# A change to a kernel

A Trainium2 kernel in raw Bass. Each change is traced through the code before it is run; then its result is given, and at the end why.

## The inputs

From the reference program:

~~~python
kernel_name = 'mk_seq_preln_d1_jaxref_r8_d4a0fb'
~~~

The reference program's inputs, by name, type and shape:

~~~text
L0_attn_x: float32 [2, 1024, 128]
L0_attn_Wq: float32 [512, 128]
L0_attn_Wk: float32 [512, 128]
L0_attn_Wv: float32 [1024, 128]
L0_attn_Wg: float32 [1024, 128]
L0_attn_Wo: float32 [128, 1024]
L0_attn_gn_weight: float32 [1024]
L0_attn_gn_bias: float32 [1024]
L0_ffn_centroids: float32 [8, 128]
L0_ffn_ln_g: float32 [8, 128]
L0_ffn_ln_b: float32 [8, 128]
L0_ffn_W1: float32 [8, 128, 512]
L0_ffn_b1: float32 [8, 512]
L0_ffn_W2: float32 [8, 512, 128]
L0_ffn_b2: float32 [8, 128]
~~~

## The kernel

This version passes the check below. Parts that the changes do not touch are left out, as marked.

~~~python
from contextlib import ExitStack
import numpy as np
import concourse.bass as bass
from concourse import mybir
F32 = mybir.dt.float32
F32R = mybir.dt.float32r
I32 = mybir.dt.int32
U32 = mybir.dt.uint32
ALU = mybir.AluOpType
ACT = mybir.ActivationFunctionType
AX = mybir.AxisListType
ds = bass.ds
P = 128
B, T, HID = 2, 1024, 128
H, D, V = 8, 64, 128
NC = T // P
HP = H // 2
E, F = 8, 512
FC = F // P
EPS = 1e-5
# ... lines 21 to 23 left out
RING = 4
LOADS = 8
ROW = 2 * HID + 8
# ... lines 27 to 38 left out
C_MASK = _col(P)
# ... lines 40 to 46 left out
C_ONES = _col(P)
# ... lines 48 to 76 left out
def preln_retention_moe_kernel(nc, x_in, wqkvg_in, wo_in, gn_in, cen_in, lng_in, lnb_in,
                               w1_in, b1_in, w2_in, b2_in, const_in, out):
    ctx = ExitStack()
    with ctx:
        def sb(name, shape, dt=F32):
            return ctx.enter_context(nc.sbuf_tensor(name, shape, dt))
        def sem(name):
            return ctx.enter_context(nc.semaphore(name))
        bucket = nc.dram_tensor("bucket", (ROWS, ROW), F32, kind="Internal").ap()
        cst = sb("cst", [P, C_ALL])
        x_all = sb("x_all", [P, B, NC, HID])
# ... lines 88 to 108 left out
        prob = sb("prob", [P, B, 2, 512])
# ... lines 110 to 113 left out
        x2 = sb("x2", [P, B, HID])
        z2 = sb("z2", [P, B, HID])
        x2T = sb("x2T", [P, B, P])
        rows = sb("rows", [P, B, ROW])
# ... lines 118 to 124 left out
        st_z = small[:, 112:124].rearrange("p (g s) -> p g s", g=B)
        var_z, mean_z, rs_z, rs2_z, pool_z, nb_z = [small[:, 124 + 2 * k:126 + 2 * k] for k in range(6)]
        tmp_z = [small[:, 136 + 2 * k:138 + 2 * k] for k in range(3)]
        eps_x = small[:, 142:158]
        st_u = sb("st_u", [P, B, H, 6])
        ve_u, rs_u, mean_u, nb_u = [small[:, 158 + 16 * k:174 + 16 * k].rearrange("p (b h) -> p b h", b=B) for k in range(4)]
        tmp_u = [small[:, 222 + 8 * k:230 + 8 * k] for k in range(3)]
        bankA, bankB, bankC, bankD = [ctx.enter_context(nc.psum_tensor(f"bank{c}", [P, 512], F32)) for c in "ABCD"]
        ring = [bankA, bankD, bankB, bankC]
        bankU = [[ctx.enter_context(nc.psum_tensor(f"bankU{b}{par}", [P, 512], F32)) for par in range(2)] for b in range(B)]
        route = sb("route", [P, 128])
        best, first = [route[:, 2 * k:2 * k + 2] for k in range(2)]
        eq, chosen, before, placed = [route[:, 16 + 16 * k:32 + 16 * k].rearrange("p (b e) -> p b e", b=B) for k in range(4)]
        ntile, tile_end, zero8 = [route[0:1, 80 + 8 * k:88 + 8 * k] for k in range(3)]
        to_row = sb("to_row", [P, B], U32)
# ... lines 140 to 161 left out
        mask_t = cst[:, C_MASK].unsqueeze(1).broadcast_to([P, HP, P])
# ... lines 163 to 174 left out
        wo_in_sem = sem("wo_in_sem")
        w1_in_sem = sem("w1_in_sem")
        w2_in_sem = sem("w2_in_sem")
        b_in = [sem("b1_in_sem"), sem("b2_in_sem")]
        w_hi_done, w_lo_done = sem("w_hi_done"), sem("w_lo_done")
        x_var, x_rstd, x_nb = sem("x_var"), sem("x_rstd"), sem("x_nb")
        xn_done = sem("xn_done")
        xT_mm, xT_hi_done, xT_lo_done = sem("xT_mm"), sem("xT_hi_done"), sem("xT_lo_done")
        g_mm, sg_done = sem("g_mm"), sem("sg_done")
        qk_mm, rot_mul, rot_add = sem("qk_mm"), sem("rot_mul"), sem("rot_add")
        v_mm, v_low_done, v_high_done = sem("v_mm"), sem("v_low_done"), sem("v_high_done")
# ... lines 186 to 191 stand in the diff
        z_var, z_rstd, z_nb, z2_done, rn_done, rs_done = (sem(n) for n in ("z_var", "z_rstd", "z_nb", "z2_done", "rn_done", "rs_done"))
        cen_mm, cen_done = sem("cen_mm"), sem("cen_done")
        x2T_mm, x2T_done, lg_mm, lg_done = sem("x2T_mm"), sem("x2T_done"), sem("lg_mm"), sem("lg_done")
        filled = sem("filled")
        fill_in = [sem(f"fill_in{n}") for n in range(NC)]
        pay_out = [sem(f"pay_out{b}") for b in range(B)]
        dve = sem("dve_chain")
        pool_init, pool_chain = sem("pool_init"), sem("pool_chain")
        chosen_done, rank_mm, rank_read, to_row_done, id_done = (
            sem(n) for n in ("chosen_done", "rank_mm", "rank_read", "to_row_done", "id_done"))
        plan_done = sem("plan_done")
# ... lines 203 to 257 left out
        def _(pool):
            chain = {"base": 0, "n": 0}
            def link(ins):
                chain["n"] += 1
                ins.then_inc(pool_chain, 1)
                pool.wait_ge(pool_chain, chain["base"] + chain["n"])
# ... lines 264 to 269 left out
            def rstd(out_ap, in_ap):
                return pool.tensor_tensor(out_ap, in_ap, half_row[:, 0:in_ap.shape[1]], ALU.pow)
            def rstd_heads(n, b):
                pool.wait_ge(u_var, 2 * n + b + 1)
                link(rstd(rs_u[:, b, :], ve_u[:, b, :]))
                pool.tensor_tensor(nb_u[:, b, :], mean_u[:, b, :], rs_u[:, b, :], ALU.mult).then_inc(u_rstd, 1)
            def rotate(n, i):
                pool.wait_ge(rot_mul, 4 * n + i + 1)
                pool.tensor_tensor(rotated(n, i), rotated(n, i), rot_sin[:, i % 2, :], ALU.add).then_inc(rot_add, 1)
            def gate(n, j):
                pool.wait_ge(za_done, 4 * n + j + 1)
                y = yT[:, 2 * j:2 * j + 2, :].rearrange("p h n -> p (h n)")
                pool.tensor_tensor(y, y, sg[:, ds(n % 2, 1), 2 * j:2 * j + 2, :].rearrange("p a h n -> p (a h n)"),
                                   ALU.mult).then_inc(y_done, 1)
            def name_rows(n):
                pool.tensor_copy(rows[:, :, 2 * HID:2 * HID + 1].rearrange("p b c -> p (b c)").bitcast(U32),
                                 cst[:, C_TOK][:, ds(n * B, B)]).then_inc(id_done, 1)
            def rows_ready(n):
                pool.wait_ge(to_row_done, n + 1)
                pool.wait_ge(rn_done, n + 1)
                pool.wait_ge(rs_done, n + 1)
                pool.wait_ge(id_done, n + 1)
            def to_bucket():
                for b in range(B):
# ... lines 294 to 336 stand in the diff
                pool.tensor_tensor(nb_x[:, c], mean_x[:, c], rs_x[:, c], ALU.mult).then_inc(x_nb, 1)
            rstd_x(0, slice(0, 2 * B))
# ... lines 339 to 362 stand in the diff
                pool.indirect_dma_start(out=out.rearrange("b t d -> (b t) d"), in_=eout[:, k % RING, :], in_offset=None,
                                        out_offset=bass.IndirectOffsetOnAxis(
                                            ap=erow[:, k % LOADS, 2 * HID:2 * HID + 1].bitcast(U32), axis=0),
                                        bounds_check=last_token, oob_is_err=False).then_inc(e_out[k % RING], 16)
            for j in range(RING):
                pool.wait_ge(e_out[j], 16 * len(range(j, SLOTS, RING)))
        @block.scalar
        def _(act):
            def normalise_x(n):
# ... lines 372 to 375 left out
                for b in range(B):
                    a = act.activation(xn[:, b, :], x_all[:, b, ds(n, 1), :].rearrange("p a d -> p (a d)"), ACT.Identity,
                                       scale=rs_x[:, ds(n * B + b, 1)], bias=nb_x[:, ds(n * B + b, 1)])
                a.then_inc(xn_done, 1)
# ... lines 380 to 391 stand in the diff
                    if prev2:
                        act.wait_ge(y_done, 4 * n - 7 + j)
                    act.activation(sg[:, ds(n % 2, 1), 2 * j:2 * j + 2, :].rearrange("p a h n -> p (a h n)"),
                                   ring[j][:, :], ACT.Silu).then_inc(sg_done, 1)
            def weigh_heads(n, j):
                act.wait_ge(zT_mm, 4 * n + 1 + j)
                for h in (2 * j, 2 * j + 1):
                    a = act.activation(yT[:, h, :], bankU[j // 2][j % 2][:, (h % 2) * 256:(h % 2) * 256 + 256], ACT.Identity,
                                       scale=gn[:, 0, h:h + 1], bias=gn[:, 1, h:h + 1])
                a.then_inc(za_done, 1)
            def copy_x2(n, bank):
                act.wait_ge(x2T_mm, n + 1)
                act.activation(x2T[:, :, :].rearrange("p b t -> p (b t)"), bank[:, 0:B * P], ACT.Copy).then_inc(x2T_done, 1)
            def copy_logits(n, bank):
                act.wait_ge(lg_mm, n + 1)
                act.activation(logit[:, :, :].rearrange("p b e -> p (b e)"), bank[:, 256:256 + B * E], ACT.Copy).then_inc(lg_done, 1)
            def copy_v(n, i, done):
                act.wait_ge(v_mm, 4 * n + i + 1)
                act.activation(v_sb[:, i // 2, 512 * (i % 2):512 * (i % 2) + 512], ring[i][:, :], ACT.Copy).then_inc(done, 1)
            def copy_qk(n):
# ... lines 412 to 445 stand in the diff
                if i == 0:
                    normalise_x(0)
                elif i == 1:
                    x_high(0)
            normalise_x(1)
            open_gate(0, False)
            for i in range(4):
                copy_v(0, i, v_low_done if i < 2 else v_high_done)
            x_high(1)
# ... lines 455 to 467 stand in the diff
            def fetch_weights(k):
                j = k % RING
                e = act.value_load(expert_i[0:1, k:k + 1], min_val=0, max_val=E - 1)
                act.activation(w1_cur[:, j % 2, :], w1[:, ds(e * F, F)], ACT.Copy)
                act.activation(b1_cur[:, j, :], b1[:, ds(e * FC, FC)], ACT.Copy).then_inc(w1_done, 1)
# ... lines 473 to 482 left out
        def _(pe):
# ... lines 484 to 487 left out
            def x_turn(n):
                pe.wait_ge(xn_done, n + 1)
                for b in range(B):
                    mm = pe.transpose(bankU[0][1][:, b * P:(b + 1) * P], xn[:, b, :], ident)
                mm.then_inc(xT_mm, 1)
            def project_qk(n, free, values):
                pe.wait_ge(xT_lo_done, n + 1)
                for i in range(4):
                    pe.wait_ge(free, values[i])
                    s = slice(1024 + 512 * (i % 2), 1536 + 512 * (i % 2))
                    split3(ring[i][:, :], xT_hi[:, i // 2, :], xT_lo[:, i // 2, :], w_hi[:, s], w_lo[:, s]).then_inc(qk_mm, 1)
            def project_g(n, prev3):
                pe.wait_ge(xT_lo_done, n + 1)
                for j in range(4):
# ... lines 502 to 505 left out
                    for c in (2 * j, 2 * j + 1):
                        s = slice(c * P, (c + 1) * P)
                        mm = split3(ring[j][:, (c % 2) * 256:(c % 2) * 256 + 256], w_hi[:, s], w_lo[:, s],
                                    xT_hi[:, :, :].rearrange("p b t -> p (b t)"), xT_lo[:, :, :].rearrange("p b t -> p (b t)"))
                    mm.then_inc(g_mm, 1)
            def project_v(n, prev2, prev):
                for i in range(4):
                    if not prev:
                        pe.wait_ge(rot_mul, 4 * n + i + 1)
                    elif i == 0:
                        if prev2:
                            pe.wait_ge(x2_done, n - 1)
                        else:
                            pe.wait_ge(sg_done, 4 * n + 1)
                    elif i >= 2:
                        pe.wait_ge(st_done, 2 * n - 3 + i)
                    else:
                        pe.wait_ge(sg_done, 4 * n + 2)
                    s = slice(2048 + 512 * (i % 2), 2560 + 512 * (i % 2))
# ... lines 525 to 530 stand in the diff
                    if j == 1 and has_x:
                        pe.wait_ge(xT_lo_done, n + 3)
                    for h in (2 * j, 2 * j + 1):
                        for b in range(B):
                            c = (h % 2) * 256 + b * P
                            mm = pe.transpose(bankU[j // 2][j % 2][:, c:c + P], z[:, b, h * V:(h + 1) * V], ident)
                    mm.then_inc(zT_mm, 1)
            def turn_qk(n, odd):
                for i in range(4):
                    pe.wait_ge(rot_add, 4 * n + i + 1)
                    pe.wait_ge(v_low_done if i < 2 else v_high_done, 2 * n + i % 2 + 1)
                    for p in range(HP):
                        mm = pe.transpose(ring[i][:, p * P:(p + 1) * P], rotated_at(odd, i)[:, p * P:(p + 1) * P], ident)
                    mm.then_inc(qkT_mm, 1)
            def rank_tokens(n, bank):
                pe.wait_ge(chosen_done, n + 1)
                o = bank[:, 0:B * E]
                pe.matmul(o, cst[:, C_TRI], chosen.rearrange("p b e -> p (b e)"), start=True, stop=False)
                pe.matmul(o, cst[:, C_ONES], before.rearrange("p b e -> p (b e)"), start=False, stop=True).then_inc(rank_mm, 1)
            def scores(n, b):
                pe.wait_ge(qkT_done, 4 * n + 2 * b + 2)
                for h in range(H):
                    par, p = h % 2, h // 2
                    q = qkT[par * D:(par + 1) * D, 2 * b, p * P:(p + 1) * P]
                    k = qkT[par * D:(par + 1) * D, 2 * b + 1, p * P:(p + 1) * P]
                    mm = pe.matmul(ring[2 * b + par][:, p * P:(p + 1) * P], k, q, start=True, stop=True)
# ... lines 557 to 566 stand in the diff
                                       start=(h == 0), stop=(h == H - 1))
                return mm
            def project_out(n):
                pe.wait_ge(y_done, 4 * n + 4)
                for b in range(B):
                    for h in range(H):
                        mm = pe.matmul(bankA[:, b * HID:(b + 1) * HID], yT[:, h, b * P:(b + 1) * P], wo[:, h, :],
                                       start=(h == 0), stop=(h == H - 1))
                mm.then_inc(wo_mm, 1)
            def retain(n, b, prev):
                pe.wait_ge(sc_done, 4 * n + 2 * b + 2)
# ... lines 578 to 586 left out
                for p in range(HP):
                    for par in range(2):
                        h = 2 * p + par
                        mm = pe.matmul(bankU[b][par][:, p * V:(p + 1) * V], prob[:, b, par, p * P:(p + 1) * P],
                                       v_sb[:, b, h * V:(h + 1) * V], start=not prev, stop=True, skip_group_check=True)
                mm.then_inc(u_mm, 1)
            def update_state(n, b, odd):
                pe.wait_ge(sg_done, 4 * n + 7 + b)
                for h in range(H):
                    par, p = h % 2, h // 2
                    mm = pe.matmul([bankB, bankC][b][par * D:(par + 1) * D, p * V:(p + 1) * V],
                                   rotated_at(odd, 2 * b + 1)[:, h * D:(h + 1) * D], v_sb[:, b, h * V:(h + 1) * V], start=True, stop=True)
                mm.then_inc(st_mm, 1)
            def turn_x2(n, bank):
                pe.wait_ge(x2_done, n + 1)
                for b in range(B):
                    mm = pe.transpose(bank[:, b * P:(b + 1) * P], x2[:, b, :], ident)
                mm.then_inc(x2T_mm, 1)
            def logits(n, bank):
                pe.wait_ge(x2T_done, n + 1)
# ... lines 607 to 673 stand in the diff
            project_g(0, False)
            pe.wait_ge(w_lo_done, 2)
            project_qk(0, sg_done, [1, 2, 3, 4])
            pe.wait_ge(w_lo_done, 3)
# ... lines 678 to 696 stand in the diff
                mm = pe.matmul(bankC[:, 0:E], cst[:, C_ONES], a[:, B - 1, :], start=(i == 0), stop=(i == 1))
            mm.then_inc(totals_mm, 1)
            pe.wait_ge(rank_read, NC)
            def turn_rows(k):
# ... lines 701 to 703 left out
                pe.transpose([bankA, bankB][k % 2][:, 0:P], erow[:, k % LOADS, HID:2 * HID], ident).then_inc(ezT_mm, 1)
            def first_layer(k):
# ... lines 706 to 709 left out
                for c in range(FC):
                    mm = pe.matmul(bankU[0][k % 2][:, c * P:(c + 1) * P], w1_cur[:, k % 2, c * P:(c + 1) * P], exT[:, k % 2, :],
                                   start=True, stop=True)
                mm.then_inc(h_mm, 1)
            def second_layer(k):
# ... lines 715 to 720 left out
                for c in range(FC):
                    if last:
                        pe.wait_ge(hid_part, c + 1)
                    mm = pe.matmul(bankU[1][k % 2][:, 0:HID], hidT[:, k % 2, c, :], w2_cur[:, k % RING, c * HID:(c + 1) * HID],
# ... lines 725 to 736 left out
        def _(eng):
            chain = {"base": 0, "n": 0}
            def link(ins):
                chain["n"] += 1
                ins.then_inc(dve, 1)
                eng.wait_ge(dve, chain["base"] + chain["n"])
            def merge_stats(st, mean, tmp):
                eng.tensor_tensor(tmp[0], st[:, :, 1], st[:, :, 4], ALU.subtract)
                eng.tensor_tensor(tmp[1], st[:, :, 2], st[:, :, 5], ALU.add)
                link(eng.tensor_tensor(tmp[2], st[:, :, 1], st[:, :, 4], ALU.add))
                eng.tensor_scalar(mean, tmp[2], -0.5, None, ALU.mult)
                link(eng.tensor_tensor(tmp[0], tmp[0], tmp[0], ALU.mult))
                link(eng.scalar_tensor_tensor(out=tmp[1], in0=tmp[0], scalar=P / 4.0, in1=tmp[1], op0=ALU.mult, op1=ALU.add))
# ... lines 750 to 753 left out
            def rotate(n, i):
# ... lines 755 to 766 left out
                eng.tensor_tensor(rot_sin[:, i % 2, :].rearrange("p (h s d) -> p h s d", h=H, s=2), src[:, :, ::-1, :], sin,
                                  ALU.mult).then_inc(rot_mul, 1)
            def head_stats(n, b):
                eng.wait_ge(u_mm, 2 * n + b + 1)
                for h in range(H):
                    ins = eng.bn_stats(st_u[:, b, h, :], bankU[b][h % 2][:, (h // 2) * V:(h // 2 + 1) * V])
                link(ins)
                merge_stats(st_u[:, b, :, :], mean_u[:, b, :], tmp_u)
                eng.scalar_tensor_tensor(out=ve_u[:, b, :], in0=tmp_u[1], scalar=1.0 / V,
                                         in1=eps_t[:, ds(n, 1), :].rearrange("p a h -> p (a h)"),
                                         op0=ALU.mult, op1=ALU.add).then_inc(u_var, 1)
            def gate(n, j):
# ... lines 779 to 784 stand in the diff
                if has_prev:
                    ins = eng.tensor_tensor(state[:, b, :], bank[:, :], state[:, b, :], ALU.add)
                else:
                    ins = eng.tensor_copy(state[:, b, :], bank[:, :])
                ins.then_inc(st_done, 1)
            def copy_v(n, i):
                eng.wait_ge(v_mm, 4 * n + i + 1)
# ... lines 792 to 798 stand in the diff
                eng.wait_ge(rank_read, n + 1)
                with nc.allow_low_precision(reason="a sum of whole numbers below 2 ** 24, one of them not zero"):
                    eng.tensor_reduce(to_row[:, :], placed, AX.X, ALU.add).then_inc(to_row_done, 1)
            def choose(n):
                eng.wait_ge(lg_done, n + 1)
                link(eng.tensor_tensor(before[:, 0, :], before[:, 1, :], chosen[:, 1, :], ALU.add))
                link(eng.tensor_reduce(best, logit[:, :, :], AX.X, ALU.max))
                link(eng.tensor_tensor(eq, logit[:, :, :], per_token(best, E), ALU.is_ge))
                link(eng.tensor_tensor(eq, eq, cst[:, C_FIRST].unsqueeze(1).broadcast_to([P, B, E]), ALU.mult))
                link(eng.tensor_reduce(first, eq, AX.X, ALU.max))
# ... lines 809 to 876 stand in the diff
                    for b in range(B):
                        ins = eng.bn_stats(st_x[:, n * B + b, :], x_all[:, b, n, :])
                link(ins)
                c = slice(n0 * B, n1 * B)
                merge_stats(st_x[:, c, :], mean_x[:, c], [t[:, c] for t in tmp_x])
                eng.tensor_scalar(ve_x[:, c], tmp_x[1][:, c], 1.0 / P, EPS, ALU.mult, ALU.add).then_inc(x_var, 1)
# ... lines 883 to 892 left out
            eng.wait_ge(c_in[1], 16)
            eng.tensor_copy(before[:, 1, :], cst[:, C_BASE])
            for i in range(4):
                rotate(0, i)
# ... lines 897 to 919 stand in the diff
            link(eng.tensor_reduce(ntile, over, AX.X, ALU.add))
            link(eng.tensor_tensor_scan(tile_end, ntile, zero8, 0.0, ALU.add, ALU.add))
            link(eng.tensor_tensor(below, tile_end.unsqueeze(1).broadcast_to([1, SLOTS, E]),
                                   cst[0:1, C_SLOT].unsqueeze(2).broadcast_to([1, SLOTS, E]), ALU.is_le))
            eng.tensor_tensor(below2, below[:, :, 0:E - 1], ntile[:, 0:E - 1].unsqueeze(1).broadcast_to([1, SLOTS, E - 1]), ALU.mult)
# ... lines 925 to 941 left out
            def hidden(k):
# ... lines 943 to 946 left out
                for c in range(FC):
                    ins = eng.tensor_scalar(hidT[:, k % 2, c, :], bankU[0][k % 2][:, c * P:(c + 1) * P],
# ... lines 949 to 976 left out
    ins = {
        "x": c(a(L0_attn_x)),
        "wqkvg": c(np.concatenate([a(w) for w in (L0_attn_Wg, L0_attn_Wq, L0_attn_Wk, L0_attn_Wv)], 0).T),
        "wo": c(a(L0_attn_Wo).reshape(HID, H, V).transpose(2, 1, 0)),
        "gn": c(np.stack([a(L0_attn_gn_weight), a(L0_attn_gn_bias)]).reshape(2, H, V).transpose(2, 0, 1)),
        "cen": c(a(L0_ffn_centroids).T),
# ... lines 983 to 996 left out
~~~

## The check

Each version is built for the chip and then run in the instruction-level simulator with its race detector on. The run must end, and the outputs must be finite and agree with the reference within bounds. A version can fail by a data race, a semaphore race, a deadlock, NaN or inf, wrong values, a read of memory that it has not written, or a refusal by the build. The simulator fills memory that was never written with NaN and refuses most reads of bytes that still belong to an earlier tile.

## Change 1, to the kernel above

~~~diff
--- before.py
+++ after.py
@@ -186,6 +186,7 @@
         qkT_mm, qkT_done = sem("qkT_mm"), sem("qkT_done")
         sc_mm, sc_done = sem("sc_mm"), sem("sc_done")
         u_mm, u_var, u_rstd, z_done = sem("u_mm"), sem("u_var"), sem("u_rstd"), sem("z_done")
+        z_dve = sem("z_dve")
         st_mm, st_done = sem("st_mm"), sem("st_done")
         zT_mm, za_done, y_done, y_dve = sem("zT_mm"), sem("za_done"), sem("y_done"), sem("y_dve")
         wo_mm, x2_done = sem("wo_mm"), sem("x2_done")
@@ -294,43 +295,58 @@
                     pool.indirect_dma_start(out=bucket, in_=rows[:, b, :], in_offset=None,
                                             out_offset=bass.IndirectOffsetOnAxis(ap=to_row[:, b:b + 1], axis=0),
                                             bounds_check=last_row, oob_is_err=False).then_inc(pay_out[b], 16)
-            def step(n, prev2, prev, cur, next1, next2):
+            def rstd_tokens(n):
+                pool.wait_ge(z_var, n + 1)
+                rstd(rs_z, tmp_z[2]).then_inc(z_rstd, 1)
+                pool.wait_ge(z_rstd, 2 * n + 1)
+                link(pool.tensor_tensor(pool_z, rs_z, rs_z, ALU.mult))
+                link(pool.tensor_tensor(pool_z, pool_z, var_z, ALU.mult))
+                link(pool.tensor_tensor(pool_z, pool_z, eps_x[:, 0:B], ALU.add))
+                rstd(rs2_z, pool_z).then_inc(z_rstd, 1)
+            def add_rows(n, stored):
+                if stored:
+                    for b in range(B):
+                        pool.wait_ge(pay_out[b], 16 * n)
+                name_rows(n)
+                pool.wait_ge(z2_done, n + 1)
+                pool.tensor_tensor(rows[:, :, 0:HID], x2[:, :, :], z2[:, :, :], ALU.add).then_inc(rs_done, 1)
+            def step(n, prev2, prev):
                 if prev:
                     gate(n - 1, 0)
-                    if cur:
-                        gate(n - 1, 1)
-                if next1:
-                    for i in range(4):
-                        rotate(n + 1, i)
+                    gate(n - 1, 1)
+                for i in range(4):
+                    rotate(n + 1, i)
                 if prev:
                     gate(n - 1, 2)
-                if prev2 and (next1 or not cur):
-                    rows_ready(n - 2)
-                if prev and cur:
+                    if prev2:
+                        rows_ready(n - 2)
                     gate(n - 1, 3)
-                if prev2 and (next1 or not cur):
+                if prev2:
                     to_bucket()
-                if cur:
-                    rstd_heads(n, 0)
-                    if prev2 and not next1:
-                        rows_ready(n - 2)
-                    rstd_heads(n, 1)
-                if prev2 and cur and not next1:
-                    to_bucket()
-                if prev:
-                    pool.wait_ge(z_var, n)
-                    rstd(rs_z, tmp_z[2]).then_inc(z_rstd, 1)
-                    pool.wait_ge(z_rstd, 2 * n - 1)
-                    link(pool.tensor_tensor(pool_z, rs_z, rs_z, ALU.mult))
-                    link(pool.tensor_tensor(pool_z, pool_z, var_z, ALU.mult))
-                    link(pool.tensor_tensor(pool_z, pool_z, eps_x[:, 0:B], ALU.add))
-                    rstd(rs2_z, pool_z).then_inc(z_rstd, 1)
-                    if prev2:
-                        for b in range(B):
-                            pool.wait_ge(pay_out[b], 16 * n - 16)
-                    name_rows(n - 1)
-                    pool.wait_ge(z2_done, n)
-                    pool.tensor_tensor(rows[:, :, 0:HID], x2[:, :, :], z2[:, :, :], ALU.add).then_inc(rs_done, 1)
+                rstd_heads(n, 0)
+                rstd_heads(n, 1)
+                if prev:
+                    rstd_tokens(n - 1)
+                    add_rows(n - 1, prev2)
+            def last_step():
+                n = NC - 1
+                for j in range(4):
+                    gate(n - 1, j)
+                rstd_heads(n, 0)
+                rstd_heads(n, 1)
+                rows_ready(n - 2)
+                to_bucket()
+                rstd_tokens(n - 1)
+                add_rows(n - 1, True)
+                gate(n, 2)
+                pool.wait_ge(fill_in[n - 1], 16)
+                rows_ready(n - 1)
+                to_bucket()
+                rstd_tokens(n)
+                add_rows(n, True)
+                pool.wait_ge(fill_in[n], 32)
+                rows_ready(n)
+                to_bucket()
             def rstd_x(i, c):
                 pool.wait_ge(x_var, i + 1)
                 link(rstd(rs_x[:, c], ve_x[:, c]))
@@ -339,24 +355,19 @@
             for i in range(4):
                 rotate(0, i)
             rstd_x(1, slice(2 * B, NT))
-            step(0, False, False, True, True, True)
-            step(1, False, True, True, True, True)
+            step(0, False, False)
+            step(1, False, True)
             for n in range(NC - 2):
                 pool.wait_ge(fill_in[n], 16)
             links = 3 + 2
             base = chain["n"]
             with pool.Fori(2, NC - 2) as n:
                 chain.update(base=(n - 2) * links + base, n=0)
-                step(n, True, True, True, True, True)
+                step(n, True, True)
                 assert chain["n"] == links, chain["n"]
             chain.update(base=(NC - 4) * links + base, n=0)
-            step(NC - 2, True, True, True, True, False)
-            step(NC - 1, True, True, True, False, False)
-            pool.wait_ge(fill_in[NC - 2], 16)
-            step(NC, True, True, False, False, False)
-            pool.wait_ge(fill_in[NC - 1], 32)
-            rows_ready(NC - 1)
-            to_bucket()
+            step(NC - 2, True, True)
+            last_step()
             for k in range(SLOTS):
                 pool.wait_ge(eo_done, k + 1)
                 pool.wait_ge(e_in[k % LOADS], 16 * (k // LOADS + 1))
@@ -380,12 +391,12 @@
             def x_high(n):
                 act.wait_ge(xT_mm, n + 1)
                 act.activation(xT_hi[:, :, :].rearrange("p b t -> p (b t)"), bankU[0][1][:, 0:B * P], ACT.Copy).then_inc(xT_hi_done, 1)
-            def normalise_heads(n, b):
+            def normalise_heads(n, b, heads):
                 act.wait_ge(u_rstd, 2 * n + b + 1)
-                for h in range(H):
+                for h in heads:
                     a = act.activation(z[:, b, h * V:(h + 1) * V], bankU[b][h % 2][:, (h // 2) * V:(h // 2 + 1) * V], ACT.Identity,
                                        scale=rs_u[:, b, h:h + 1], bias=nb_u[:, b, h:h + 1])
-                a.then_inc(z_done, 1)
+                return a
             def open_gate(n, prev2):
                 for j in range(4):
                     act.wait_ge(g_mm, 4 * n + j + 1)
@@ -412,34 +423,37 @@
                 for i in range(4):
                     act.wait_ge(qkT_mm, 4 * n + i + 1)
                     act.activation(qkT[:, i, :], ring[i][:, :], ACT.Copy).then_inc(qkT_done, 1)
-            def step(n, prev2, prev, cur, next1, next2):
+            def step(n, prev, next2):
                 if prev:
                     for j in range(4):
                         weigh_heads(n - 1, j)
-                        if j == 1 and not cur:
-                            copy_logits(n - 2, bankB)
-                if next1:
-                    open_gate(n + 1, prev)
+                open_gate(n + 1, prev)
                 if next2:
                     normalise_x(n + 2)
-                if cur:
-                    normalise_heads(n, 0)
-                    normalise_heads(n, 1)
-                if next1:
-                    copy_v(n + 1, 2, v_high_done)
-                    copy_v(n + 1, 3, v_high_done)
-                if prev and next1:
+                normalise_heads(n, 0, range(H)).then_inc(z_done, 1)
+                normalise_heads(n, 1, range(HP))
+                if prev:
                     copy_x2(n - 1, bankU[0][0])
+                normalise_heads(n, 1, range(HP, H)).then_inc(z_done, 1)
+                copy_v(n + 1, 2, v_high_done)
+                copy_v(n + 1, 3, v_high_done)
                 if next2:
                     x_high(n + 2)
-                if next1:
-                    copy_qk(n + 1)
-                if prev and next1:
+                if prev:
                     copy_logits(n - 1, bankU[0][0])
-                if not next1:
-                    copy_x2(n - 1, bankB)
-                if not cur:
-                    copy_logits(n - 1, bankB)
+                copy_qk(n + 1)
+            def last_step():
+                n = NC - 1
+                for j in range(4):
+                    weigh_heads(n - 1, j)
+                normalise_heads(n, 0, range(H)).then_inc(z_done, 1)
+                copy_x2(n - 1, bankB)
+                normalise_heads(n, 1, range(0, H, 2)).then_inc(z_done, 1)
+                copy_logits(n - 1, bankB)
+                for j in range(4):
+                    weigh_heads(n, j)
+                copy_x2(n, bankB)
+                copy_logits(n, bankB)
             for i in range(3):
                 act.wait_ge(w_in[i], 16)
                 act.activation(w_hi[:, 1024 * i:1024 * i + 1024], w_raw[:, 1024 * i:1024 * i + 1024], ACT.Copy).then_inc(w_hi_done, 1)
@@ -455,13 +469,12 @@
             copy_qk(0)
             act.wait_ge(x_nb, 2)
             act.wait_ge(small_in, 64)
-            step(0, False, False, True, True, True)
-            step(1, False, True, True, True, True)
+            step(0, False, True)
+            step(1, True, True)
             with act.Fori(2, NC - 2) as n:
-                step(n, True, True, True, True, True)
-            step(NC - 2, True, True, True, True, False)
-            step(NC - 1, True, True, True, False, False)
-            step(NC, True, True, False, False, False)
+                step(n, True, True)
+            step(NC - 2, True, False)
+            last_step()
             act.wait_ge(plan_done, 1)
             for w in (w1_in_sem, w2_in_sem, b_in[0]):
                 act.wait_ge(w, 16)
@@ -525,6 +538,8 @@
                     split3(ring[i][:, :], xT_hi[:, i // 2, :], xT_lo[:, i // 2, :], w_hi[:, s], w_lo[:, s]).then_inc(v_mm, 1)
             def turn_z(n, logits_read, has_x):
                 pe.wait_ge(z_done, 2 * n + 2)
+                if isinstance(n, int) and n == NC - 1:
+                    pe.wait_ge(z_dve, 1)
                 for j in range(4):
                     if j == 0 and logits_read is not None:
                         pe.wait_ge(lg_done, logits_read)
@@ -557,10 +572,10 @@
                     if h >= H - 2:
                         mm.then_inc(sc_mm, 1)
             def project_out_pair(n, j):
-                if j % 2 == 0:
-                    pe.wait_ge(y_done, 4 * n + j // 2 + 1)
+                if j == 2:
+                    pe.wait_ge(y_done, 4 * n + 1)
                 else:
-                    pe.wait_ge(y_dve, j // 2 + 1)
+                    pe.wait_ge(y_dve, min(j, 2) + 1)
                 for h in (2 * j, 2 * j + 1):
                     for b in range(B):
                         mm = pe.matmul([bankC, bankU[0][0]][b][:, 0:HID], yT[:, h, b * P:(b + 1) * P], wo[:, h, :],
@@ -607,67 +622,56 @@
                 for b in range(B):
                     mm = pe.matmul(bank[:, 256 + b * E:256 + (b + 1) * E], x2T[:, b, :], centred[:, :], start=True, stop=True)
                 mm.then_inc(lg_mm, 1)
-            def step(n, odd, prev2, prev, cur, next1, next2):
-                if cur:
-                    scores(n, 0)
-                    scores(n, 1)
-                if prev:
-                    turn_z(n - 1, (n - 1 if cur else n - 2) if prev2 else None, next1)
-                if next1:
-                    project_qk(n + 1, sc_done, [4 * n + i + 1 for i in range(4)])
-                if not cur:
-                    logits(n - 2, bankB)
-                    pe.wait_ge(rank_read, n - 2)
-                    project_out_pair(n - 1, 0)
-                    project_out_pair(n - 1, 1)
-                if cur and not next1:
-                    retain(n, 0, prev)
+            def step(n, odd, prev2, prev, next2):
+                scores(n, 0)
+                scores(n, 1)
+                if prev:
+                    turn_z(n - 1, n - 1 if prev2 else None, True)
+                project_qk(n + 1, sc_done, [4 * n + i + 1 for i in range(4)])
                 if prev2:
-                    if next1:
-                        pe.wait_ge(rot_mul, 4 * n + 5)
-                        rank_tokens(n - 2, bankA)
-                    elif cur:
-                        pe.wait_ge(sc_done, 4 * n + 4)
-                        rank_tokens(n - 2, bankC)
-                    else:
-                        pe.wait_ge(x2_done, n - 1)
-                        rank_tokens(n - 2, bankA)
-                if next1:
-                    retain(n, 0, prev)
-                if next1:
-                    project_g(n + 1, prev2)
-                if cur:
-                    retain(n, 1, prev)
-                if prev and cur:
-                    if next1:
-                        pe.wait_ge(sg_done, 4 * n + 5)
-                    else:
-                        pe.wait_ge(sc_done, 4 * n + 1)
+                    pe.wait_ge(rot_mul, 4 * n + 5)
+                    rank_tokens(n - 2, bankA)
+                retain(n, 0, prev)
+                project_g(n + 1, prev2)
+                retain(n, 1, prev)
+                if prev:
+                    pe.wait_ge(sg_done, 4 * n + 5)
                     project_out(n - 1)
-                if not cur:
-                    project_out_pair(n - 1, 2)
-                    project_out_pair(n - 1, 3).then_inc(wo_mm, 1)
-                if next1:
-                    update_state(n, 0, odd)
-                    update_state(n, 1, odd)
-                    project_v(n + 1, prev, True)
-                    if prev:
-                        pe.wait_ge(z_done, 2 * n + 1)
-                        turn_x2(n - 1, bankU[0][0])
-                elif cur:
-                    pe.wait_ge(sc_done, 4 * n + 3)
-                    turn_x2(n - 1, bankB)
-                else:
-                    pe.wait_ge(lg_done, n - 1)
-                    turn_x2(n - 1, bankB)
-                    logits(n - 1, bankB)
+                update_state(n, 0, odd)
+                update_state(n, 1, odd)
+                if prev:
+                    pe.wait_ge(z_done, 2 * n + 1)
+                    turn_x2(n - 1, bankU[0][0])
+                project_v(n + 1, prev, True)
+                if prev:
+                    logits(n - 1, bankU[0][0])
                 if next2:
                     pe.wait_ge(z_done, 2 * n + 1)
                     x_turn(n + 2)
-                if next1:
-                    turn_qk(n + 1, 1 - odd)
-                if next1 and prev:
-                    logits(n - 1, bankU[0][0])
+                turn_qk(n + 1, 1 - odd)
+            def last_step():
+                n = NC - 1
+                scores(n, 0)
+                scores(n, 1)
+                turn_z(n - 1, n - 1, False)
+                retain(n, 0, True)
+                pe.wait_ge(sc_done, 4 * n + 4)
+                rank_tokens(n - 2, bankC)
+                retain(n, 1, True)
+                pe.wait_ge(sc_done, 4 * n + 1)
+                project_out(n - 1)
+                pe.wait_ge(sc_done, 4 * n + 3)
+                turn_x2(n - 1, bankB)
+                logits(n - 1, bankB)
+                turn_z(n, n - 1, False)
+                rank_tokens(n - 1, bankA)
+                pe.wait_ge(rank_read, n - 1)
+                for j in range(4):
+                    mm = project_out_pair(n, j)
+                mm.then_inc(wo_mm, 1)
+                pe.wait_ge(lg_done, n)
+                turn_x2(n, bankB)
+                logits(n, bankB)
             pe.wait_ge(id_in, 16)
             x_turn(0)
             pe.wait_ge(w_lo_done, 1)
@@ -678,19 +682,18 @@
             project_v(0, False, False)
             x_turn(1)
             turn_qk(0, 0)
-            step(0, 0, False, False, True, True, True)
+            step(0, 0, False, False, True)
             pe.wait_ge(c_in[1], 16)
             pe.wait_ge(small_in, 64)
             pe.matmul(bankU[0][0][:, 256:256 + E], cst[:, C_ONES], cen[:, :], start=True, stop=True).then_inc(cen_mm, 1)
             pe.wait_ge(wo_in_sem, 16)
             pe.wait_ge(cen_done, 1)
-            step(1, 1, False, True, True, True, True)
+            step(1, 1, False, True, True)
             with pe.Fori(1, NC // 2 - 1) as m:
                 for odd in range(2):
-                    step(2 * m + odd, odd, True, True, True, True, True)
-            step(NC - 2, 0, True, True, True, True, False)
-            step(NC - 1, 1, True, True, True, False, False)
-            step(NC, 0, True, True, False, False, False)
+                    step(2 * m + odd, odd, True, True, True)
+            step(NC - 2, 0, True, True, False)
+            last_step()
             pe.wait_ge(x2_done, NC)
             rank_tokens(NC - 1, bankA)
             for i, a in enumerate((before, chosen)):
@@ -779,6 +782,12 @@
                 eng.wait_ge(za_done, 4 * n + j + 1)
                 y = yT[:, 2 * j:2 * j + 2, :].rearrange("p h n -> p (h n)")
                 eng.tensor_tensor(y, y, sg[:, n % 2, 2 * j:2 * j + 2, :].rearrange("p h n -> p (h n)"), ALU.mult).then_inc(y_dve, 1)
+            def normalise_heads(n, b, heads):
+                eng.wait_ge(u_rstd, 2 * n + b + 1)
+                for h in heads:
+                    ins = eng.tensor_scalar(z[:, b, h * V:(h + 1) * V], bankU[b][h % 2][:, (h // 2) * V:(h // 2 + 1) * V],
+                                            rs_u[:, b, h:h + 1], nb_u[:, b, h:h + 1], ALU.mult, ALU.add)
+                ins.then_inc(z_dve, 1)
             def state_add(n, b, has_prev):
                 eng.wait_ge(st_mm, 2 * n + b + 1)
                 bank = [bankB, bankC][b]
@@ -792,7 +801,10 @@
                 eng.tensor_copy(v_sb[:, 0, 512 * i:512 * i + 512], ring[i][:, :]).then_inc(v_low_done, 1)
             def per_token(ap, n):
                 return ap.unsqueeze(2).broadcast_to([P, B, n])
-            def place_tokens(n, bank):
+            def place_tokens(n, bank, stored=False):
+                if stored:
+                    for b in range(B):
+                        eng.wait_ge(pay_out[b], 16 * n)
                 eng.wait_ge(rank_mm, n + 1)
                 eng.tensor_tensor(placed, bank[:, 0:B * E].rearrange("p (b e) -> p b e", b=B), chosen,
                                   ALU.mult).then_inc(rank_read, 1)
@@ -809,68 +821,87 @@
                 link(eng.tensor_tensor(chosen, eq, per_token(first, E), ALU.is_equal))
                 eng.tensor_tensor(before[:, 1, :], before[:, 0, :], chosen[:, 0, :], ALU.add).then_inc(chosen_done, 1)
                 eng.wait_ge(chosen_done, n + 1)
-            def step(n, prev2, prev, cur, next1, next2):
-                if cur:
-                    for i in range(4):
-                        eng.wait_ge(sc_mm, 4 * n + i + 1)
-                        eng.tensor_tensor(prob[:, i // 2, i % 2, :].rearrange("p (h n) -> p h n", h=HP),
-                                          ring[i][:, :].rearrange("p (h n) -> p h n", h=HP), mask_t, ALU.mult).then_inc(sc_done, 1)
-                if not cur:
-                    gate(n - 1, 1)
+            def mask_scores(n):
+                for i in range(4):
+                    eng.wait_ge(sc_mm, 4 * n + i + 1)
+                    eng.tensor_tensor(prob[:, i // 2, i % 2, :].rearrange("p (h n) -> p h n", h=HP),
+                                      ring[i][:, :].rearrange("p (h n) -> p h n", h=HP), mask_t, ALU.mult).then_inc(sc_done, 1)
+            def token_stats(n):
+                eng.wait_ge(x2_done, n + 1)
+                for b in range(B):
+                    ins = eng.bn_stats(st_z[:, b, :], x2[:, b, :])
+                link(ins)
+                merge_stats(st_z, mean_z, tmp_z)
+                eng.tensor_scalar(var_z, tmp_z[1], 1.0 / P, None, ALU.mult)
+                eng.tensor_scalar(tmp_z[2], tmp_z[1], 1.0 / P, EPS, ALU.mult, ALU.add).then_inc(z_var, 1)
+            def add_residual(n):
+                eng.wait_ge(wo_mm, n + 1)
+                eng.tensor_tensor(x2[:, :, :], x_all[:, :, ds(n, 1), :].rearrange("p b a d -> p b (a d)"),
+                                  bankA[:, 0:B * HID].rearrange("p (b d) -> p b d", b=B), ALU.add).then_inc(x2_done, 1)
+            def add_last_residual(n):
+                eng.wait_ge(wo_mm, n + 1)
+                for b in range(B):
+                    ins = eng.tensor_tensor(x2[:, b, :], x_all[:, b, n, :], [bankC, bankU[0][0]][b][:, 0:HID], ALU.add)
+                ins.then_inc(x2_done, 1)
+            def normalise_tokens(n):
+                eng.wait_ge(z_rstd, 2 * n + 1)
+                for b in range(B):
+                    ins = eng.tensor_scalar(z2[:, b, :], x2[:, b, :], mean_z[:, b:b + 1], rs_z[:, b:b + 1], ALU.add, ALU.mult)
+                ins.then_inc(z2_done, 1)
+            def scale_rows(n, stored):
+                eng.wait_ge(z2_done, n + 1)
+                if stored:
+                    for b in range(B):
+                        eng.wait_ge(pay_out[b], 16 * n)
+                eng.wait_ge(z_rstd, 2 * n + 2)
+                for b in range(B):
+                    ins = eng.tensor_scalar(rows[:, b, HID:2 * HID], z2[:, b, :], rs2_z[:, b:b + 1], None, ALU.mult)
+                ins.then_inc(rn_done, 1)
+            def step(n, prev2, prev, next2):
+                mask_scores(n)
+                for i in range(4):
+                    rotate(n + 1, i)
                 if prev2:
-                    choose(n - 2)
-                if not cur:
-                    gate(n - 1, 3)
-                if next1:
-                    for i in range(4):
-                        rotate(n + 1, i)
-                if prev2 and (next1 or not cur):
                     place_tokens(n - 2, bankA)
-                if cur:
-                    head_stats(n, 0)
-                    head_stats(n, 1)
-                if cur and not next1:
-                    place_tokens(n - 2, bankC)
-                if prev:
-                    eng.wait_ge(wo_mm, n)
-                    if cur:
-                        eng.tensor_tensor(x2[:, :, :], x_all[:, :, ds(n - 1, 1), :].rearrange("p b a d -> p b (a d)"),
-                                          bankA[:, 0:B * HID].rearrange("p (b d) -> p b d", b=B), ALU.add).then_inc(x2_done, 1)
-                    else:
-                        for b in range(B):
-                            ins = eng.tensor_tensor(x2[:, b, :], x_all[:, b, n - 1, :], [bankC, bankU[0][0]][b][:, 0:HID], ALU.add)
-                        ins.then_inc(x2_done, 1)
-                    eng.wait_ge(x2_done, n)
-                    for b in range(B):
-                        ins = eng.bn_stats(st_z[:, b, :], x2[:, b, :])
-                    link(ins)
-                    merge_stats(st_z, mean_z, tmp_z)
-                    eng.tensor_scalar(var_z, tmp_z[1], 1.0 / P, None, ALU.mult)
-                    eng.tensor_scalar(tmp_z[2], tmp_z[1], 1.0 / P, EPS, ALU.mult, ALU.add).then_inc(z_var, 1)
-                if next1:
-                    state_add(n, 0, prev)
-                    state_add(n, 1, prev)
-                if not cur:
-                    choose(n - 1)
-                if prev:
-                    eng.wait_ge(z_rstd, 2 * n - 1)
-                    for b in range(B):
-                        ins = eng.tensor_scalar(z2[:, b, :], x2[:, b, :], mean_z[:, b:b + 1], rs_z[:, b:b + 1], ALU.add, ALU.mult)
-                    ins.then_inc(z2_done, 1)
-                    eng.wait_ge(z2_done, n)
-                if next1:
-                    copy_v(n + 1, 0)
-                    copy_v(n + 1, 1)
-                if prev:
-                    if prev2:
-                        for b in range(B):
-                            eng.wait_ge(pay_out[b], 16 * n - 16)
-                    eng.wait_ge(z_rstd, 2 * n)
-                    for b in range(B):
-                        ins = eng.tensor_scalar(rows[:, b, HID:2 * HID], z2[:, b, :], rs2_z[:, b:b + 1], None, ALU.mult)
-                    ins.then_inc(rn_done, 1)
+                head_stats(n, 0)
+                head_stats(n, 1)
+                if prev:
+                    add_residual(n - 1)
+                    token_stats(n - 1)
+                state_add(n, 0, prev)
+                state_add(n, 1, prev)
+                if prev:
+                    normalise_tokens(n - 1)
+                copy_v(n + 1, 0)
+                copy_v(n + 1, 1)
+                if prev:
+                    scale_rows(n - 1, prev2)
                 if next2:
                     x_low(n + 2)
+                if prev:
+                    choose(n - 1)
+            def last_step():
+                n = NC - 1
+                mask_scores(n)
+                head_stats(n, 0)
+                head_stats(n, 1)
+                place_tokens(n - 2, bankC)
+                add_residual(n - 1)
+                token_stats(n - 1)
+                normalise_heads(n, 1, range(1, H, 2))
+                choose(n - 1)
+                gate(n, 0)
+                normalise_tokens(n - 1)
+                gate(n, 1)
+                place_tokens(n - 1, bankA, True)
+                scale_rows(n - 1, True)
+                gate(n, 3)
+                add_last_residual(n)
+                token_stats(n)
+                choose(n)
+                normalise_tokens(n)
+                scale_rows(n, True)
+                place_tokens(n, bankA, True)
             def x_stats(i, n0, n1):
                 eng.wait_ge(x_in_sem[i], 16 * B)
                 for n in range(n0, n1):
@@ -897,23 +928,21 @@
             x_stats(1, 2, NC)
             x_low(1)
             eng.wait_ge(k_in[0], 32)
-            step(0, False, False, True, True, True)
+            step(0, False, False, True)
             eng.wait_ge(cen_mm, 1)
             eng.scalar_tensor_tensor(out=centred[:, :], in0=bankU[0][0][:, 256:256 + E], scalar=-1.0 / HID, in1=cen[:, :],
                                      op0=ALU.mult, op1=ALU.add).then_inc(cen_done, 1)
             eng.wait_ge(k_in[1], 32)
-            step(1, False, True, True, True, True)
+            step(1, False, True, True)
             links = 4 + 2 * 4 + 6
             base = chain["n"]
             with eng.Fori(2, NC - 2) as n:
                 chain.update(base=(n - 2) * links + base, n=0)
-                step(n, True, True, True, True, True)
+                step(n, True, True, True)
                 assert chain["n"] == links, chain["n"]
             chain.update(base=(NC - 4) * links + base, n=0)
-            step(NC - 2, True, True, True, True, False)
-            step(NC - 1, True, True, True, False, False)
-            step(NC, True, True, False, False, False)
-            place_tokens(NC - 1, bankA)
+            step(NC - 2, True, True, False)
+            last_step()
             eng.wait_ge(totals_mm, 1)
             link(eng.tensor_tensor(over, bankC[0:1, 0:E].unsqueeze(2).broadcast_to([1, E, NT]),
                                    cst[0:1, C_STEP].rearrange("p (e j) -> p e j", e=E), ALU.is_gt))
~~~

### Trace

1. The hunks, in order.
- Semaphores: adds `z_dve`.
- Pool: splits out `rstd_tokens`, `add_rows`, `step` and `last_step`; touches `pay_out`, `z_rstd`, `y_done`, `fill_in`, `rows`, `x2`, `z2`.
- Pool calls: two steps, the loop, step 6, then `last_step`.
- ScalarE: `normalise_heads` takes a head list. `copy_x2` moves between the halves of batch 1, and `copy_logits` moves before `copy_qk`. `last_step` uses bankB.
- PE: `turn_z(7)` waits on `z_dve`. `project_out_pair` gets new counts. `turn_x2` moves before `project_v` and `logits` directly after it. `last_step` is added.
- VectorE: adds `normalise_heads` and `place_tokens(stored)`. `choose(n-1)` closes step n, where `choose(n-2)` used to run. The helpers and `last_step` are added.

2. Link counts. Per VectorE loop trip: `head_stats` 1+3 twice, `token_stats` 4, `choose` 6, so 18 = `4 + 2 * 4 + 6`. `choose(0)` in step 1 falls before `base = chain["n"]` is read, so the base includes it. Pool: two links from `rstd_heads` and three from `rstd_tokens`, so 5 = `3 + 2`. Both asserts hold.

3. Does the loop deadlock with `copy_x2` in the middle of normalising? At n=4, ScalarE waits `x2T_mm` 4. PE `turn_x2(3)` needs `z_done` 9 (batch 0, already issued) and `x2_done` 4. VectorE gives that after both `head_stats` and after `wo_mm` 4. PE `project_out(3)` needs `sg_done` 21 and `y_done` 16. `open_gate(5)` precedes the normalising on ScalarE. Pool `gate(3,3)` needs `to_row_done` 3, from `place_tokens(2)`, whose `rank_tokens` was issued earlier on PE with `chosen_done` 3 from step 3. `update_state` needs `sg_done` up to 24. No edge returns.

4. Does `logits(3)` hit a read of bankU[0][0]? It waits `x2T_done` 4, so `copy_x2` has read the bank, and `z_done` 9 covers the normalising. The other half being normalised is in bankU[1]. At n=5, `turn_z(4, 4, True)` waits `lg_done` 4, so logits(3) have been copied before the bank is reused. The Trainium skill demands ordering by bank and quadrant; these waits give it.

5. ScalarE's later order is copy_v, x_high, copy_logits, copy_qk; PE's is project_v, logits, x_turn, turn_qk. `x_high` waits on `x_turn`, which follows logits; logits need only the earlier `x2T_done`. VectorE reaches `choose(n-1)` after `x_low`, and `lg_done` follows without needing VectorE. That closes.

6. Can `choose(n-1)` overwrite what `rank_tokens(n-2)` reads? `place_tokens(n-2)` waited `rank_mm` n-1 earlier in the same step, and `rank_read` covers its own read of `chosen`. The `logit` buffer is rewritten only behind `x2_done` n, later on VectorE than `choose(n-2)`. In step 1 the values of `chosen` come from an initialisation in left-out lines; `before[:, 1]` is copied in a printed line before step 0. Nothing printed puts the initialisation later.

7. `to_row` in the loop: `scale_rows(n-2)` in step n-1 waited `pay_out` 16*(n-2), so scatter n-3 has landed before `place_tokens(n-2)`. For n=7, `place_tokens(5)` is covered by 80. `place_tokens(6, bankA, True)` waits 96, which scatter 5 gives; `place_tokens(7)` waits 112, from scatter 6. The Trainium skill says only the full DMA count proves completion, and these are full counts, with the next scatter behind the next `to_row_done`.

8. Last step, n=7, split normalising. ScalarE takes even heads of batch 1 from bankU[1][0]; VectorE takes odd heads from bankU[1][1]. Is `z` still being read by `turn_z(6)`? VectorE waits `u_rstd` 16, which derives from `u_mm` 16 of `retain(7,1)`, after `turn_z(6)` on PE; the skill states matmuls complete in program order. Scale and bias match: x*rs_u + nb_u, both [P,1] SBUF scalars with one PSUM tensor input. `turn_z(7)` waits `z_done` 16 and `z_dve` 1, so both halves exist.

9. Banks of the last step. `rank_tokens(5, bankC)` follows `sc_done` 32. `project_out(6)` into bankA follows `sc_done` 29. `turn_x2(6, bankB)` follows 31. `rank_tokens(6, bankA)` follows `turn_x2(6)`, which waited `x2_done` 7, so bankA has been read. Output pairs go to bankC and bankU[0][0]: `rank_read` 6 frees bankC, and `y_dve` 1 implies `za_done` 29, so ScalarE has read bankU[0][0]. `turn_x2(7, bankB)` waits `lg_done` 7.

10. Gate counts. VectorE gates 0, 1, 3 give `y_dve` 1, 2, 3; `min(j, 2) + 1` gives 1, 2, 3. Pool's only gate is 2, giving `y_done` 29 = 4*7+1. `weigh_heads(7)` overwrites `yT` only after `zT_mm` 29 and up, after `project_out(6)` on PE.

11. Last-step progress. VectorE: `choose(6)` needs `lg_done` 7, which ScalarE gives after its even heads. `gate(7,0)` needs `turn_z(7)`, whose `z_dve` was already issued. `normalise_tokens(6)` needs `z_rstd` 13; Pool has scattered rows 5 using `to_row_done` 6, already made. Pool `add_rows(6)` needs `z2_done` 7, then `gate(7,2)`. `add_last_residual(7)` needs `wo_mm` 8. `choose(7)` needs `lg_done` 8; ScalarE has only the weighs before the copies. Pool `rstd_tokens(7)` needs `z_var` 8, and scatter 6 needs `rn_done` 7, from `scale_rows(6)` before `gate(7,3)`. No cycle.

12. Are statistics or rows overwritten early? `token_stats(7)` follows `scale_rows(6)`, which waited `z_rstd` 14, after Pool read `var_z` and `tmp_z[2]`. `x2` for 7 is written behind `y_done` 29, after Pool's `add_rows(6)`. `rows` writes wait 96 and 112. Scatter 6 follows `fill_in[6]` and scatter 7 follows `fill_in[7]` at 32.

13. The tail: rank 7 and the totals into bankC wait `x2_done` 8, after the residual read bankC. Expert use of bankB comes after `chosen_done` 8, which implies `lg_done` 8.

14. Every traced access is ordered. The riskiest is the two-engine normalising of `z` and bankU[1], closed by `pe.wait_ge(z_dve, 1)` beside `z_done` 16. The remaining doubt lies in left-out waits of `retain` and in the initialisation of `chosen`. The forecast is a pass.

Verdict before the run: it passes the check (chance of passing: 85 in 100).

### Result

The version passed the check. It also gave the right result on a Trainium2 chip.

## Why change 1 passed

A near version failed with a data race:

~~~text
RaceCondition: Single-core race (core 0)
WRITE(to_row) without proper synchronization with prior op READ(to_row) that updates pay_out0 to 96, but this WRITE only waited on pay_out0 >= 80.
Prior Instruction I-725 :  PL DMACopy wait:S[id_done]>=6 out=[dt.float32@bucket_set:[[264, 17280], [1, 264]]] in=[dt.float32@rows_set:[[528, 128], [1, 264]], dt.uint32@to_row_set:[[2, 128], [1, 1]], R[Pool_val_17279_433]] queue=qPoolDynamic mode=Copy oob_is_err=False cce_op=AluOpType.bypass single_packet=False ant_dge_precooked=False  update:S[pay_out0]+=16
[cut]
~~~

From that version to this one:

~~~diff
--- before.py
+++ after.py
@@ -802,5 +802,8 @@
             def per_token(ap, n):
                 return ap.unsqueeze(2).broadcast_to([P, B, n])
-            def place_tokens(n, bank):
+            def place_tokens(n, bank, stored=False):
+                if stored:
+                    for b in range(B):
+                        eng.wait_ge(pay_out[b], 16 * n)
                 eng.wait_ge(rank_mm, n + 1)
                 eng.tensor_tensor(placed, bank[:, 0:B * E].rearrange("p (b e) -> p b e", b=B), chosen,
@@ -891,5 +894,5 @@
                 normalise_tokens(n - 1)
                 gate(n, 1)
-                place_tokens(n - 1, bankA)
+                place_tokens(n - 1, bankA, True)
                 scale_rows(n - 1, True)
                 gate(n, 3)
@@ -899,5 +902,5 @@
                 normalise_tokens(n)
                 scale_rows(n, True)
-                place_tokens(n, bankA)
+                place_tokens(n, bankA, True)
             def x_stats(i, n0, n1):
                 eng.wait_ge(x_in_sem[i], 16 * B)
~~~

The easiest break is the reuse of `to_row`. Pool's indirect DMA reads its offsets from `to_row[:, b:b + 1]`, and `place_tokens` rewrites the buffer. Scatter k brings `pay_out[b]` to 16*(k+1), so writing the rows of chunk n needs 16*n.

Inside `step`, `scale_rows(n - 1, prev2)` waits 16*(n-1) on VectorE, which is what the next trip's `place_tokens(n - 1)` needs. This also protects `place_tokens(5)` at 80. `last_step` calls `place_tokens(6)` before `scale_rows(6, True)`, so the earlier wait is one scatter short. Its `place_tokens(7)` comes after `scale_rows(7, True)`, which already waits 112.

The near version shows this. I-725 waits `id_done` >= 6, so it is the scatter of chunk 5 and brings `pay_out0` to 96. The next write of `to_row`, likely the `tensor_reduce` of `place_tokens(6)`, had waited only for 80. With `True`, `eng.wait_ge(pay_out[b], 16 * n)` waits 96 for chunk 6. For chunk 7 it waits 112, which only repeats the wait of `scale_rows(7, True)` just before it, so the deciding wait is the one for chunk 6.

The rule comes from the message and the code: a write by a compute engine must wait for the completion of the DMA that reads those bytes. The DMA skill page adds that only the full increment proves completion. The waits close no cycle, since the row data and offsets that scatters 5 and 6 need from VectorE are produced earlier in its order, and the fills have their own semaphores.

The trace in hindsight. The forecast was right. Step 7 decided it: 80 covers chunk 5, 96 chunk 6 and 112 chunk 7, which matches the message's 96 against 80. Steps 8 to 12 recount correctly for banks, gate counts and progress in `last_step`. The waits of `retain` and the initial values of `chosen` rested on left-out lines, as step 14 says. The passing simulator run settles those doubts for the checker, and the correct chip result supports them for the run made there.

To carry over. When a peeled last iteration moves the write of a DMA's offset buffer ahead of the call that used to wait for that DMA, recount the completion value the writing engine has already waited for against the last DMA that reads the buffer.
